# A change to a kernel

A Trainium2 kernel in raw Bass. Each change is traced through the code before it is run; then its result is given, and at the end why.

## The inputs

The reference program's inputs, by name, type and shape:

~~~text
x: float32 [3125, 256]
src: int32 [50000]
dst: int32 [50000]
edge_type_200: int32 [50000]
edge_type_8: int32 [50000]
L0_gnn_W1: float32 [256, 256]
L0_gnn_b1: float32 [256]
L0_gnn_W2: float32 [256, 256]
L0_gnn_b2: float32 [256]
L0_gnn_W3: float32 [256, 256]
L0_gnn_b3: float32 [256]
L1_gnn_weight: float32 [8, 256, 256]
L1_gnn_gamma: float32 [256]
L1_gnn_beta: float32 [256]
L2_gnn_W0_self: float32 [256, 256]
L2_gnn_W0_neigh: float32 [256, 256]
L2_gnn_b0: float32 [256]
L2_gnn_W1_self: float32 [256, 256]
L2_gnn_W1_neigh: float32 [256, 256]
L2_gnn_b1: float32 [256]
L2_gnn_W2_self: float32 [256, 256]
L2_gnn_W2_neigh: float32 [256, 256]
L2_gnn_b2: float32 [256]
L3_gnn_rel_emb: float32 [200, 256]
L3_gnn_weight_neighbor: float32 [256, 256]
L3_gnn_a: float32 [768, 1]
L3_gnn_W3: float32 [768, 768]
L3_gnn_loop_weight: float32 [256, 256]
L3_gnn_evolve_loop_weight: float32 [256, 256]
~~~

## The kernel

This version passes the check below. Parts that the changes do not touch are left out, as marked.

~~~python
import concourse.bass as bass
from concourse import mybir
from contextlib import ExitStack
F32 = mybir.dt.float32
BF16 = mybir.dt.bfloat16
F16 = mybir.dt.float16
I16 = mybir.dt.int16
I32 = mybir.dt.int32
ALU = mybir.AluOpType
ACT = mybir.ActivationFunctionType
AX = mybir.AxisListType
P = 128
N = 3125
D = 256
E = 50000
NT = -(-N // P)
# ... lines 17 to 29 left out
UN = 5
# ... lines 31 to 33 left out
        self.sem = ctx.enter_context(nc.semaphore(name))
# ... lines 35 to 38 left out
    def inc(self, ins, times=1):
# ... lines 40 to 48 left out
def edge_memory(nc, ctx, c, part):
# ... lines 50 to 62 left out
    c.xs = sb("xs", [P, UN, D])
# ... lines 64 to 66 left out
    c.bias = sb("bias", [P, 3, D])
# ... lines 68 to 79 left out
def allocate(nc, ctx, c):
    def sb(name, shape, dt=F32):
        return ctx.enter_context(nc.sbuf_tensor(name, shape, dt))
    def sem(name):
        return Count(ctx, nc, name)
# ... lines 85 to 92 left out
    c.ident = sb("ident", [P, P])
    c.ones = sb("ones", [P, P])
# ... lines 95 to 98 left out
    c.psum = [ctx.enter_context(nc.psum_tensor(f"bank{k}", [P, 512], F32)) for k in range(8)]
# ... lines 100 to 103 left out
    c.s_store = sem("stored")
# ... lines 105 to 109 left out
    c.s_scaled = sem("tile_scaled")
    c.s_tr = sem("tile_transposed")
    c.s_xt = sem("tile_xt_ready")
    c.s_lin = sem("tile_product_done")
    c.s_out = sem("tile_out_ready")
    c.s_odd = sem("odd_banks_out")
    c.s_slot = [sem(f"slot_stored{k}") for k in range(UN)]
    c.s_cols = sem("columns_staged")
    c.s_by = sem("scores_read_off")
    c.s_alpha = sem("alpha_ready")
    c.s_score = sem("scores_ready")
    c.s_rel = sem("relation_steps")
# ... lines 122 to 127 stand in the diff
    c.s_post = sem("tile_sum_ready")
    c.s_row = [sem(f"tile_loaded{k}") for k in range(2)]
    c.s_sent = [sem(f"tile_sent{k}") for k in range(2)]
    c.s_split = sem("groups_split")
    c.s_keep = sem("counts_kept")
    c.s_back = [sem(f"counts_loaded{k}") for k in range(NT // UN)]
# ... lines 134 to 138 left out
    c.planes = nc.dram_tensor("visit_planes", [6, P, NIP], F32, kind="Internal").ap()
    c.counts = nc.dram_tensor("count_matrix", [NT // UN, P, NT, UN * P], F16, kind="Internal").ap()
    c.rests = nc.dram_tensor("count_rests", [NT, P, NT * P], F16, kind="Internal").ap()
    c.xbuf = nc.dram_tensor("layer_input", [NT * P, D], F32, kind="Internal").ap()
    c.hbuf = [nc.dram_tensor(f"hidden{k}", [NT * P, D], F32, kind="Internal").ap() for k in range(2)]
    c.rec = nc.dram_tensor("edge_records", [EP, 4], I32, kind="Internal").ap()
    c.rtab = nc.dram_tensor("relation_table", [NT * P * NREL, D], F32, kind="Internal").ap()
    c.ltab = nc.dram_tensor("scored_table", [NT * P, D + 4], F32, kind="Internal").ap()
    c.tab = nc.dram_tensor("row_table", [NT * P, D], F32, kind="Internal").ap()
def phase_constants_and_planes(nc, c, p):
# ... lines 149 to 151 left out
    with nc.Block() as block:
        @block.gpsimd
        def _(pool):
# ... lines 155 to 163 left out
            ch.inc(nc.gpsimd.memset(c.ones[:, :], 1.0))
# ... lines 165 to 178 left out
        def _(dve):
# ... lines 180 to 182 left out
            ch.inc(v.tensor_scalar(c.ident[:, :], c.lane[:, :], p.part_no[:, 0:1], None, ALU.is_equal))
# ... lines 184 to 191 left out
            ch.step(v.tensor_tensor_scan(p.run[:, :, :].rearrange("p t j -> p (t j)"),
                                         p.zero[:, 0:1].broadcast_to([P, (NT + 1) * NC]), flat, 0.0,
                                         ALU.add, ALU.add))
# ... lines 195 to 198 left out
        def _(pe):
            pe.wait_ge(c.s_dve.sem, c.s_dve.n)
            nc.tensor.matmul(c.psum[0][:, 0:NT + 1], p.lower[:, :], p.cnt[:, :], start=True, stop=True)
            nc.tensor.matmul(c.psum[1][:, 0:NT + 1], c.ones[:, :], p.cnt[:, :], start=True, stop=True
                             ).then_inc(c.s_pe.sem, 1)
# ... lines 204 to 206 left out
    with nc.Block() as block:
        pe1 = c.s_pe.n
        @block.vector
        def _(dve):
# ... lines 211 to 214 left out
            ch.step(v.tensor_tensor_scan(p.base[:, 1:nb + 1], p.zero[:, 0:1].broadcast_to([P, nb]),
                                         c.psum[1][:, 0:nb], 0.0, ALU.add, ALU.add))
            ch.step(v.tensor_tensor(p.corr[:, :], p.base[:, 0:nb], c.psum[0][:, 0:nb], ALU.add))
            ch.step(v.tensor_tensor(p.corr[:, :], p.corr[:, :], p.before[:, 0:nb], ALU.subtract))
            ch.step(v.tensor_scalar(p.corr[:, :], p.corr[:, :], -1.0, None, ALU.add))
            ch.step(v.tensor_tensor(p.run[:, :, :], p.run[:, :, :],
                                    p.corr[:, :].unsqueeze(2).broadcast_to([P, nb, NC]), ALU.add))
            ch.step(v.tensor_tensor(p.run[:, :, :], p.run[:, :, :], p.inb[:, :, :], ALU.mult))
            ch.step(v.tensor_reduce(p.place[:, :], p.run[:, :, :].rearrange("p t j -> p j t"), AX.X, ALU.add))
# ... lines 224 to 227 left out
            ch.step(v.tensor_reduce(p.moved[:, 0:1], p.off[:, :], AX.X, ALU.add))
        @block.tensor
        def _(pe):
            pe.wait_ge(c.s_dve.sem, c.s_dve.n)
            nc.tensor.matmul(c.psum[2][:, 0:1], c.ones[:, :], p.moved[:, 0:1], start=True, stop=True
                             ).then_inc(c.s_pe.sem, 1)
    c.s_pe.n += 1
    with nc.Block() as block:
        dve1, pool1 = c.s_dve.n, c.s_pool.n
        @block.vector
        def _(dve):
            ch = Chain(dve, c.s_dve)
            ch.step(nc.vector.tensor_scalar(p.flag[:, 0:1], c.psum[2][:, 0:1], 1.0, None, ALU.min))
        @block.gpsimd
        def _(pool):
# ... lines 243 to 250 left out
            with pool.Else():
                with pool.Fori(0, NC) as j:
# ... lines 253 to 256 left out
                    nc.gpsimd.tensor_tensor(p.spare[:, 0:1], p.place_i[:, 0:1], p.place_i[:, 0:1], ALU.add)
# ... lines 258 to 260 left out
def phase_visits(nc, c, p):
# ... lines 262 to 266 left out
    with nc.Block() as block:
        @block.scalar
        def _(act):
            act.dma_start(tiles_view(c.xbuf), c.x[:, :, :]).then_inc(c.s_input.sem, 16)
        @block.gpsimd
        def _(pool):
            ch = Chain(pool, c.s_pool)
            ch.inc(nc.gpsimd.memset(p.last_dst[:, :], 0))
            ch.inc(nc.gpsimd.iota(p.visit_no[:, :], [[1, NIP]], base=0, channel_multiplier=0,
                                  allow_small_or_imprecise_dtypes=True))
            ch.inc(nc.gpsimd.iota(p.chunk_no[:, :], [[P, NQ]], base=0, channel_multiplier=1,
                                  allow_small_or_imprecise_dtypes=True))
        @block.sync
        def _(sp):
            sp.wait_ge(c.s_pool.sem, pool0 + 1)
            ends = c.rec.rearrange("(j e) k -> j (e k)", e=P)
            with nc.allow_non_contiguous_dma(reason="one word per chunk"):
                for q in range(NQ):
                    rows = P if q < NQ - 1 else tail
                    sp.dma_start(p.last_dst[0:rows, q:q + 1], ends[q * P:q * P + rows, 4 * (P - 1) + 1:4 * (P - 1) + 2]
                                 ).then_inc(c.s_load.sem, 16)
        @block.vector
        def _(dve):
# ... lines 290 to 301 left out
            with dve.Fori(1, NC // NLO // 2) as it:
                for s in range(2):
                    dve.wait_ge(c.s_pe.sem, pe0 + it * 2 + s)
                    onehots(it * 2 + 1 + s, (1 + s) % 2).then_inc(c.s_sel.sem, 1)
        @block.tensor
        def _(pe):
# ... lines 308 to 316 left out
            with pe.Fori(0, NC // NLO // 2) as it:
                for s in range(2):
                    pe.wait_ge(c.s_sel.sem, it * 2 + 2 + s)
# ... lines 320 to 344 left out
        def _(pe):
            pe.wait_ge(c.s_dve.sem, c.s_dve.n)
            for q in range(NQ):
                nc.tensor.matmul(c.psum[0][:, :], c.ones[:, :], p.gone[:, q, :],
                                 start=q == 0, stop=q == NQ - 1)
            ins = nc.tensor.matmul(c.psum[6][:, 0:1], c.ones[:, :], p.many[:, 0:1], start=True, stop=True)
            ins.then_inc(c.s_pe.sem, 1)
# ... lines 352 to 354 left out
        def _(dve):
            ch = Chain(dve, c.s_dve)
            v = nc.vector
            ch.inc(v.tensor_scalar(c.heavy[0:1, 0:1], c.psum[6][0:1, 0:1], 1.0, None, ALU.min))
            ch.step(v.tensor_scalar(p.chunk_row[:, :], c.psum[0][:, :], float(NC - 1), None, ALU.min))
            ch.step(v.tensor_tensor(p.tile_f[:, :], p.visit_no[:, :], p.chunk_row[:, :], ALU.subtract))
        @block.tensor
        def _(pe):
            pe.wait_ge(c.s_dve.sem, c.s_dve.n)
            for q in range(NQ):
                ins = nc.tensor.transpose(c.psum[1][:, q * P:(q + 1) * P], p.chunk_row[:, q * P:(q + 1) * P],
                                          c.ident[:, :])
            ins.then_inc(c.s_pe.sem, 1)
# ... lines 368 to 371 left out
        def _(dve):
            ch = Chain(dve, c.s_dve)
            ch.step(nc.vector.tensor_copy(p.chunk_of[:, :], c.psum[1][:, 0:NQ * P:P]))
            dve.wait_ge(c.s_fetch.sem, 16 * NQ)
            for k in range(4):
                ch.inc(nc.vector.tensor_copy(p.fetched_f[:, :, k, :],
                                             p.fetched[:, :, :].rearrange("p q (e k) -> p q e k", k=4)[:, :, :, k]))
        @block.gpsimd
        def _(pool):
            pool.wait_ge(c.s_dve.sem, dve1 + 1)
            rows = c.rec.rearrange("(j e) k -> j (e k)", e=P)
            for q in range(NQ):
                nc.gpsimd.indirect_dma_start(p.fetched[:, q, :], None, rows,
                                             bass.IndirectOffsetOnAxis(p.chunk_of[:, q:q + 1], 0)
                                             ).then_inc(c.s_fetch.sem, 16)
        @block.tensor
        def _(pe):
            pe.wait_ge(c.s_dve.sem, c.s_dve.n)
            for k in range(4):
                for q in range(NQ):
                    ins = nc.tensor.transpose(c.psum[2 + k][:, q * P:(q + 1) * P], p.fetched_f[:, q, k, :],
                                              c.ident[:, :])
            ins.then_inc(c.s_pe.sem, 1)
    c.s_pe.n += 1
    with nc.Block() as block:
# ... lines 397 to 427 left out
        def _(sp):
            sp.wait_ge(c.s_dve.sem, c.s_dve.n)
            for k, plane in enumerate((c.col_dst, p.src_plain, c.col_et)):
                sp.dma_start(c.planes[k, :, :], plane[:, :]).then_inc(c.s_store.sem, 16)
            for k, plane in enumerate((c.col_src, c.col_src8)):
                sp.dma_start(c.planes[3 + k, :, :].bitcast(I32), plane[:, :]).then_inc(c.s_store.sem, 16)
            sp.wait_ge(c.s_store.sem, c.s_store.n + 16 * 5)
            sp.wait_ge(c.s_input.sem, 16)
    c.s_store.n += 16 * 5
def phase_rsqrt(nc, c, out, inp, n):
    dve0, act0 = c.s_dve.n, c.s_scaled.n
    root, sq = c.root[:, 0:n], c.root[:, n:2 * n]
    with nc.Block() as block:
        @block.scalar
        def _(act):
            nc.scalar.activation(root, inp[:, :], ACT.Sqrt).then_inc(c.s_scaled.sem, 1)
        @block.vector
        def _(dve):
            ch = Chain(dve, c.s_dve)
            v = nc.vector
            dve.wait_ge(c.s_scaled.sem, act0 + 1)
# ... lines 449 to 474 left out
        p.before = sb("p_before", [P, NT + 2])
# ... lines 476 to 521 left out
def gather_groups(nc, c, pool, table, index, width):
    st0, mm0 = c.s_stage.n, c.s_mm.n
    def group(g, slot, first):
# ... lines 525 to 528 left out
        pool.wait_ge(c.s_stage.sem, g + (st0 + 1))
        nc.gpsimd.tensor_tensor(c.idle[:, 0:1], c.node_no[:, 0:1], c.node_no[:, 0:1], ALU.add)
# ... lines 531 to 536 left out
    with pool.Fori(1, NG // DEEP) as it:
        for slot in range(DEEP):
            group(it * DEEP + slot, slot, False)
def phase_edges(nc, c, m, table, index):
# ... lines 541 to 543 left out
    with nc.Block() as block:
        @block.gpsimd
        def _(pool):
            gather_groups(nc, c, pool, table, index, D)
        @block.vector
        def _(dve):
            def group(g, half, first):
                if not first:
# ... lines 552 to 556 left out
                if not (first and half == 0):
# ... lines 558 to 566 left out
            with dve.Fori(1, NG // 2) as it:
                for half in range(2):
                    group(it * 2 + half, half, False)
        @block.tensor
        def _(pe):
# ... lines 572 to 574 left out
            def group(g, slot, turn, first):
# ... lines 576 to 578 left out
                for j in range(GRP):
                    k = slot * GRP + j
                    pe.wait_ge(c.s_gat[k].sem, turn * 16 + (gat0[k] + 16))
                    if first and j == 0:
# ... lines 583 to 593 left out
            with pe.Fori(1, NG // DEEP) as it:
                for slot in range(DEEP):
                    group(it * DEEP + slot, slot, it, False)
        @block.scalar
        def _(act):
            for t in range(NT):
                end = act.value_load(c.ends[0:1, t:t + 1], min_val=1, max_val=NI)
                act.wait_ge(c.s_mm.sem, end + mm0)
                nc.scalar.copy(c.acc[:, t, 0:D], c.psum[0][:, 0:D]).then_inc(c.s_taken.sem, 1)
# ... lines 603 to 612 left out
        def _(sp):
            for dst, src in loads:
                sp.dma_start(dst, src).then_inc(c.s_load.sem, 16)
            sp.wait_ge(c.s_load.sem, c.s_load.n + 16 * len(loads))
# ... lines 617 to 619 left out
def each_tile(eng, body):
    with eng.Fori(0, NT // UN) as it:
        for s in range(UN):
            body(it * UN + s, s)
def tile_of(ap, t):
    return ap[:, bass.ds(t, 1), :].rearrange("p o d -> p (o d)")
def col_of(ap, t):
    return ap[:, bass.ds(t, 1)]
def phase_norm(nc, c, from_dram=None, loads=(), to_dram=None, magnitudes=False):
    groups = [slice(g * UN, (g + 1) * UN) for g in range(NT // UN)]
    row0 = [x.n for x in c.s_back]
    with nc.Block() as block:
# ... lines 632 to 642 left out
        def _(dve):
            v = nc.vector
            ch = Chain(dve, c.s_dve)
            for g, tiles in enumerate(groups):
                if from_dram is not None:
                    dve.wait_ge(c.s_back[g].sem, row0[g] + 32)
                ch.step(v.tensor_tensor(c.x[:, tiles, :], c.x[:, tiles, :], c.h[:, tiles, :], ALU.add))
# ... lines 650 to 655 left out
            ch.step(v.tensor_scalar(c.var[:, :], c.mv[:, :, 1], EPS, None, ALU.add))
# ... lines 657 to 664 left out
    with nc.Block() as block:
# ... lines 666 to 678 left out
        def _(sp):
            if to_dram is not None:
                whole = to_dram.shape[0] // P
                for g in range(len(groups)):
                    sp.wait_ge(c.s_dve.sem, dve0 + step * (g + 1))
                    tiles = slice(g * UN, min((g + 1) * UN, whole))
                    sp.dma_start(to_dram[tiles.start * P:tiles.stop * P, :].rearrange("(t p) d -> p t d", p=P),
                                 c.x[:, tiles, :]).then_inc(c.s_store.sem, 16)
                if whole < NT:
                    sp.dma_start(to_dram[whole * P:N, :], c.x[0:LAST, whole, :]).then_inc(c.s_store.sem, 16)
                sp.wait_ge(c.s_store.sem, c.s_store.n + 16 * parts)
    if to_dram is not None:
        c.s_store.n += 16 * parts
def phase_start(nc, c):
    with nc.Block() as block:
        @block.vector
        def _(dve):
            ch = Chain(dve, c.s_dve)
            ch.step(nc.vector.memset(c.x[:, NT - 1, :], 0.0))
            nc.vector.memset(c.valid[:, :], 0.0).then_inc(c.s_add.sem, 1)
        @block.gpsimd
        def _(pool):
            ch = Chain(pool, c.s_pool)
            ch.inc(nc.gpsimd.iota(c.node_no[:, :], [[0, P]], base=0, channel_multiplier=1,
                                  allow_small_or_imprecise_dtypes=True))
            ch.step(nc.gpsimd.iota(c.lane_r[:, :], [[1, R]], base=0, channel_multiplier=0,
                                   allow_small_or_imprecise_dtypes=True))
# ... lines 706 to 712 stand in the diff
    dram = c.rtab.rearrange("(n r) d -> n (r d)", r=NREL)
    with nc.Block() as block:
# ... lines 715 to 723 stand in the diff
                nc.scalar.copy(c.xt[:, s, :], banks_t[s]).then_inc(c.s_xt.sem, 1)
                if not early:
                    act.wait_ge(c.s_slot[s].sem, turn_of(t) * 16 + slot0[s])
                for q in range(0, QB, 2):
                    act.wait_ge(c.s_lin.sem, t * QB + (lin0 + q + 1))
                    nc.scalar.copy(rows[:, s, q * 512:(q + 1) * 512], c.psum[3 + q][:, :]).then_inc(c.s_out.sem, 1)
            unrolled(act, body)
        @block.vector
        def _(dve):
            def body(t, s, early):
                if not early:
                    dve.wait_ge(c.s_slot[s].sem, turn_of(t) * 16 + slot0[s])
                for q in range(1, QB, 2):
                    dve.wait_ge(c.s_lin.sem, t * QB + (lin0 + q + 1))
                    nc.vector.tensor_copy(rows[:, s, q * 512:(q + 1) * 512], c.psum[3 + q][:, :]
                                          ).then_inc(c.s_odd.sem, 1)
# ... lines 740 to 763 stand in the diff
                sp.wait_ge(c.s_out.sem, t * (QB // 2) + (out0 + QB // 2))
                sp.wait_ge(c.s_odd.sem, t * (QB // 2) + (c.s_odd.n + QB // 2))
                sp.dma_start(dram[t * P:(t + 1) * P, :], rows[:, s, :]).then_inc(c.s_slot[s].sem, 16)
            for t in range(NT):
# ... lines 768 to 774 stand in the diff
    c.s_odd.n += NT * QB // 2
    for s in c.s_slot:
        s.n += 16 * (NT // UN)
class Turn:
    now = 0
def turn_of(t):
    return Turn.now
def unrolled(eng, body):
    Turn.now = 0
    for s in range(UN):
        body(s, s, True)
    with eng.Fori(1, NT // UN) as it:
        Turn.now = it
        for s in range(UN):
            body(it * UN + s, s, False)
def phase_batch_norm(nc, c):
    groups = [slice(g * UN, (g + 1) * UN) for g in range(NT // UN)]
    def add_up(data, tiles, tail):
        for t in range(tiles.start, tiles.stop):
            ins = nc.tensor.matmul(c.psum[0][:, 0:D], tail if t == NT - 1 else c.ones[:, :], data[:, t, :],
                                   start=t == 0, stop=t == NT - 1)
        return ins
    with nc.Block() as block:
        @block.tensor
        def _(pe):
            add_up(c.accd, slice(0, NT), c.ones[:, :]).then_inc(c.s_pe.sem, 1)
        @block.vector
        def _(dve):
            ch = Chain(dve, c.s_dve)
            ch.inc(nc.vector.tensor_scalar(c.valid[:, :], c.node_no[:, :], float(LAST), None, ALU.is_lt))
    c.s_pe.n += 1
    dve0 = c.s_dve.n
    with nc.Block() as block:
        @block.gpsimd
        def _(pool):
            for tiles in groups:
                ins = nc.gpsimd.tensor_tensor(c.x[:, tiles, :], c.x[:, tiles, :],
                                              c.bias[:, 1:2, :].broadcast_to([P, UN, D]), ALU.add)
                Chain(pool, c.s_pool).inc(ins)
        @block.vector
        def _(dve):
            v = nc.vector
            ch = Chain(dve, c.s_dve)
            ch.step(v.tensor_scalar(c.mean[:, :], c.psum[0][:, 0:D], 1.0 / N, None, ALU.mult))
            for tiles in groups:
                ch.step(v.tensor_tensor(c.accd[:, tiles, :], c.accd[:, tiles, :],
                                        c.mean[:, :].unsqueeze(1).broadcast_to([P, UN, D]), ALU.subtract))
                ch.inc(v.tensor_tensor(c.h[:, tiles, :], c.accd[:, tiles, :], c.accd[:, tiles, :], ALU.mult))
        @block.tensor
        def _(pe):
            for g, tiles in enumerate(groups):
                pe.wait_ge(c.s_dve.sem, dve0 + 2 * g + 3)
                ins = add_up(c.h, tiles, c.valid[:, :])
            ins.then_inc(c.s_pe.sem, 1)
    c.s_pe.n += 1
    with nc.Block() as block:
        @block.vector
        def _(dve):
            ch = Chain(dve, c.s_dve)
            ch.step(nc.vector.tensor_scalar(c.mean[:, :], c.psum[0][:, 0:D], 1.0 / N, EPS, ALU.mult, ALU.add))
    phase_rsqrt(nc, c, c.gain, c.mean, D)
    with nc.Block() as block:
        @block.vector
        def _(dve):
            v = nc.vector
            ch = Chain(dve, c.s_dve)
            ch.step(v.tensor_tensor(c.gain[:, :], c.gain[:, :], c.bias[:, 0, :], ALU.mult))
            for tiles in groups:
                ch.inc(v.tensor_tensor(c.h[:, tiles, :], c.accd[:, tiles, :],
                                       c.gain[:, :].unsqueeze(1).broadcast_to([P, UN, D]), ALU.mult))
def transpose_relations(nc, c, m):
    rest = R - P
    for k in range(2):
        nc.tensor.transpose(c.psum[0][:, k * D:k * D + P], m.rel[:, 0, k * P:(k + 1) * P], c.ident[:, :])
        ins = nc.tensor.transpose(c.psum[0][:, k * D + P:k * D + R], m.rel[0:rest, 1, k * P:(k + 1) * P],
                                  c.ident[0:rest, 0:rest])
# ... lines 851 to 853 left out
def phase_relation_scores(nc, c, m):
    pe0, act0 = c.s_pe.n, c.s_scaled.n
# ... lines 856 to 860 left out
    with nc.Block() as block:
        @block.vector
        def _(dve):
            v = nc.vector
            ch = Chain(dve, c.s_dve)
            for q in range(6):
                ch.step(v.tensor_tensor_reduce(out=c.h[:, 4:7, :].rearrange("p t d -> p (t d)"), in0=w3[:, q, :],
                                               in1=a_row, scale=1.0, scalar=0.0, op0=ALU.mult, op1=ALU.add,
# ... lines 869 to 872 left out
        def _(pe):
            transpose_relations(nc, c, m).then_inc(c.s_pe.sem, 1)
        @block.scalar
        def _(act):
            act.wait_ge(c.s_pe.sem, pe0 + 1)
            for k in range(2):
                ins = nc.scalar.copy(m.rel_t[:, k, :], c.psum[0][:, k * D:k * D + R])
            ins.then_inc(c.s_scaled.sem, 1)
    c.s_pe.n += 1
    c.s_scaled.n += 1
    with nc.Block() as block:
        @block.tensor
        def _(pe):
            for k in range(2):
                ins = nc.tensor.matmul(c.psum[1][:, 0:R], m.wide[:, k, :], m.rel_t[:, k, :], start=k == 0, stop=k == 1)
            ins.then_inc(c.s_pe.sem, 1)
        @block.vector
        def _(dve):
            ch = Chain(dve, c.s_dve)
            dve.wait_ge(c.s_pe.sem, c.s_pe.n + 1)
            ch.inc(nc.vector.tensor_copy(m.rel_score[:, :], c.psum[1][:, 0:R]))
            ch.inc(nc.vector.memset(m.by_rel[:, NI:NIP], 0.0))
    c.s_pe.n += 1
def phase_attention_weights(nc, c, m):
    pe0, act0 = c.s_pe.n, c.s_scaled.n
# ... lines 898 to 901 left out
    with nc.Block() as block:
# ... lines 903 to 915 left out
        def _(pe):
            transpose_relations(nc, c, m).then_inc(c.s_pe.sem, 1)
            pe.wait_ge(c.s_scaled.sem, act0 + 1)
# ... lines 919 to 925 left out
        def _(act):
            act.wait_ge(c.s_pe.sem, pe0 + 1)
            for k in range(2):
                ins = nc.scalar.copy(m.rel_t[:, k, :], c.psum[0][:, k * D:k * D + R])
            ins.then_inc(c.s_scaled.sem, 1)
    c.s_pe.n += 2
    c.s_scaled.n += 1
def phase_node_scores(nc, c, m):
    tr0, xt0, lin0, out0 = (s.n for s in (c.s_tr, c.s_xt, c.s_lin, c.s_out))
    banks = [c.psum[t][:, 0:D] for t in range(4)]
    with nc.Block() as block:
        @block.scalar
        def _(act):
            for t in range(NT):
                act.wait_ge(c.s_tr.sem, tr0 + t + 1)
                if t >= 4:
                    act.wait_ge(c.s_lin.sem, lin0 + t - 3)
                nc.scalar.copy(c.xt[:, t % 4, :], banks[t % 4]).then_inc(c.s_xt.sem, 1)
        @block.tensor
        def _(pe):
            def transposes(t):
                if t >= 4:
                    pe.wait_ge(c.s_xt.sem, xt0 + t - 3)
                for k in range(2):
                    ins = nc.tensor.transpose(banks[t % 4][:, k * P:(k + 1) * P], c.x[:, t, k * P:(k + 1) * P],
                                              c.ident[:, :])
                ins.then_inc(c.s_tr.sem, 1)
            def products(t):
                bank = c.psum[4 + t % 4]
                pe.wait_ge(c.s_xt.sem, xt0 + t + 1)
                if t >= 4:
                    pe.wait_ge(c.s_out.sem, out0 + t - 3)
# ... lines 958 to 963 left out
                ins.then_inc(c.s_lin.sem, 1)
# ... lines 965 to 971 left out
        def _(dve):
            for t in range(NT):
                bank = c.psum[4 + t % 4]
                dve.wait_ge(c.s_lin.sem, lin0 + t + 1)
                nc.vector.tensor_copy(m.dst_score[:, t * P:(t + 1) * P], bank[:, 0:P])
                nc.vector.tensor_copy(c.acc[:, t, D:D + 1], bank[:, P:P + 1]).then_inc(c.s_out.sem, 1)
        @block.sync
        def _(sp):
            for g in range(NT // UN):
                tiles = slice(g * UN, (g + 1) * UN)
                sp.wait_ge(c.s_out.sem, out0 + (g + 1) * UN)
                sp.dma_start(c.ltab.rearrange("(t p) d -> p t d", p=P)[:, tiles, :], c.acc[:, tiles, 0:D + 4]
                             ).then_inc(c.s_store.sem, 16)
            sp.wait_ge(c.s_store.sem, c.s_store.n + 16 * (NT // UN))
# ... lines 986 to 988 left out
def phase_attention_edges(nc, c, m):
# ... lines 990 to 993 left out
    with nc.Block() as block:
        @block.gpsimd
        def _(pool):
            gather_groups(nc, c, pool, c.ltab, c.col_src, D + 4)
        @block.scalar
        def _(act):
            def relations(g, half, first):
                if not first:
                    act.wait_ge(c.s_mm.sem, g * GRP + (mm0 - GRP))
                for j in range(GRP):
                    nc.scalar.activation(m.rel_hot[:, half * GRP + j, :], m.lane_r[:, :], ACT.Square,
                                         bias=c.col_et[:, bass.ds(g * GRP + j, 1)]).then_inc(c.s_rel.sem, 1)
                act.wait_ge(c.s_rel.sem, g * GRP + (rel0 + GRP))
                hot = m.rel_hot[:, half * GRP:(half + 1) * GRP, :]
                nc.scalar.activation(hot, hot, ACT.Relu, bias=c.ones[:, 0:1], scale=-1.0).then_inc(c.s_hot.sem, 1)
# ... lines 1009 to 1011 left out
            def take(g, first):
                word = act.value_load(c.words[0:1, bass.ds(g, 1)], min_val=0, max_val=NT << GRP)
                with act.If((word & ((1 << GRP) - 1)) != 0):
                    tile = word >> GRP
                    for j in range(1 if first else 0, GRP):
                        begins = (word >> j) & 1
                        with act.If(begins == 1):
                            act.wait_ge(c.s_mm.sem, g * GRP + (mm0 + j))
                            into = c.acc[:, bass.ds(within_tiles(tile), 1), :].rearrange("p o d -> p (o d)")
                            nc.scalar.copy(into, c.psum[0][:, 0:D + R]).then_inc(c.s_taken.sem, 1)
# ... lines 1022 to 1034 left out
            nc.scalar.copy(c.acc[:, NT - 1, :], c.psum[0][:, 0:D + R]).then_inc(c.s_taken.sem, 1)
# ... lines 1036 to 1083 left out
        def _(pe):
            def products(j, slot, start):
                sel, k = c.sel[:, (slot % 2) * GRP + j, :], slot * GRP + j
                nc.tensor.matmul(c.psum[0][:, 0:D], sel, c.gat[:, k, 0:D], start=start, stop=False,
                                 skip_group_check=True)
                nc.tensor.matmul(c.psum[0][:, D:D + R], sel, m.rel_hot[:, (slot % 2) * GRP + j, :], start=False,
                                 stop=False, skip_group_check=True).then_inc(c.s_mm.sem, 1)
# ... lines 1091 to 1126 left out
def phase_attention_linear(nc, c, m):
    sc0, tr0, xt0, lin0, out0, dve0 = (s.n for s in (c.s_scaled, c.s_tr, c.s_xt, c.s_lin, c.s_out, c.s_dve))
    rest = R - P
    banks = [(c.psum[0], c.psum[1], c.psum[2], c.psum[3]), (c.psum[4], c.psum[5], c.psum[6], c.psum[7])]
    with nc.Block() as block:
        @block.vector
        def _(dve):
# ... lines 1134 to 1136 left out
            first = c.s_dve.n
            for t in range(NT):
                b = banks[t % 2]
                if t >= 2:
                    dve.wait_ge(c.s_tr.sem, tr0 + t - 1)
                dve.wait_ge(c.s_lin.sem, lin0 + t + 1)
                v.tensor_scalar(c.tmp[:, t % 2, :], b[2][:, 0:D], 0.0, None, ALU.max).then_inc(c.s_dve.sem, 1)
                dve.wait_ge(c.s_dve.sem, first + 2 * t + 1)
                v.scalar_tensor_tensor(c.h[:, t, :], b[3][:, 0:D], c.has_in[:, t:t + 1], c.tmp[:, t % 2, :],
                                       ALU.mult, ALU.add).then_inc(c.s_dve.sem, 1)
                dve.wait_ge(c.s_dve.sem, first + 2 * t + 2)
                v.scalar_tensor_tensor(c.h[:, t, :], b[3][:, D:2 * D], m.no_in[:, t:t + 1], c.h[:, t, :],
                                       ALU.mult, ALU.add).then_inc(c.s_out.sem, 1)
            c.s_dve.n += 2 * NT
        @block.scalar
        def _(act):
            for t in range(NT):
                b = banks[t % 2]
                if t >= 2:
                    act.wait_ge(c.s_lin.sem, lin0 + t - 1)
                act.wait_ge(c.s_tr.sem, tr0 + t + 1)
                nc.scalar.copy(m.xt3[:, t % 2, 0:2 * D], b[0][:, :])
                nc.scalar.copy(m.xt3[:, t % 2, 2 * D:3 * D], b[1][:, 0:D]).then_inc(c.s_xt.sem, 1)
        @block.tensor
        def _(pe):
            def transposes(t):
                b = banks[t % 2]
                if t >= 2:
                    pe.wait_ge(c.s_xt.sem, xt0 + t - 1)
# ... lines 1166 to 1171 left out
                ins.then_inc(c.s_tr.sem, 1)
            def products(t):
                b = banks[t % 2]
                pe.wait_ge(c.s_xt.sem, xt0 + t + 1)
                if t >= 2:
                    pe.wait_ge(c.s_out.sem, out0 + t - 1)
# ... lines 1178 to 1185 left out
                ins.then_inc(c.s_lin.sem, 1)
# ... lines 1187 to 1203 left out
def phase_build_counts(nc, c):
# ... lines 1205 to 1216 left out
    with nc.Block() as block:
        @block.sync
        def _(sp):
            for dst, k in ((col_dst, 0), (col_src, 1)):
                sp.dma_start(dst, c.planes[k, :, :]).then_inc(c.s_load.sem, 16)
            for k, (dst, src) in enumerate(counts_parts(c)):
                sp.wait_ge(c.s_taken.sem, tak0 + NB * UN * (k + 1))
                sp.dma_start(dst, src).then_inc(c.s_keep.sem, 16)
        @block.gpsimd
        def _(pool):
            nc.gpsimd.iota(lane16, [[1, NT * P]], base=0, channel_multiplier=0,
                           allow_small_or_imprecise_dtypes=True).then_inc(c.s_pool.sem, 1)
        @block.vector
        def _(dve):
            dve.wait_ge(c.s_load.sem, load0 + 32)
            dve.wait_ge(c.s_pool.sem, pool0 + 1)
            def group(g, half, first):
                if not (first and half < 2):
# ... lines 1235 to 1239 left out
                for j in range(GS):
                    if not (first and half == 0 and j < RING):
# ... lines 1242 to 1246 left out
            with dve.Fori(1, NG // 2) as it:
                for half in range(2):
                    group(it * 2 + half, half, False)
        @block.tensor
        def _(pe):
# ... lines 1252 to 1262 left out
            def products(j, half, start, ended):
# ... lines 1264 to 1271 left out
            def group(g, half, first):
# ... lines 1273 to 1275 left out
                for j in range(GS):
                    pe.wait_ge(c.s_hot.sem, g * GS + (hot0 + j + 1))
                    if first and j == 0:
                        products(j, half, True, None)
                        continue
                    begins = (word >> j) & 1
                    with pe.If(begins == 1):
                        with pe.If(heavy == 1):
                            leave_rest(within_tiles(tile))
                        products(j, half, True, tile)
                    with pe.Else():
                        products(j, half, False, None)
# ... lines 1288 to 1290 left out
            with pe.Fori(1, NG // 2) as it:
                for half in range(2):
                    group(it * 2 + half, half, False)
# ... lines 1294 to 1296 left out
        def _(act):
            heavy = act.value_load(c.heavy[0:1, 0:1], min_val=0, max_val=1)
            def bank(b, buf):
                n = min(per_bank, NT - b * per_bank)
                return nc.scalar.copy(buf[:, b * per_bank:b * per_bank + n, :],
# ... lines 1302 to 1325 left out
def phase_split(nc, c, source, loads, reload=False):
    RG = UN
    ring = c.raw[:, 1280:1280 + 2 * RG * D].rearrange("p (s t d) -> p s t d", s=2, t=RG)
    load0, dve0, pe0, act0, spl0 = (x.n for x in (c.s_load, c.s_dve, c.s_pe, c.s_scaled, c.s_split))
    row0 = [x.n for x in c.s_row]
    turns = NT // RG
    with nc.Block() as block:
# ... lines 1333 to 1344 left out
        def _(pe):
            pe.wait_ge(c.s_dve.sem, dve0 + 1)
            nc.tensor.transpose(c.psum[7][0:1, 0:P], c.biggest[:, 0:1], c.ident[:, :]).then_inc(c.s_pe.sem, 1)
            pe.wait_ge(c.s_dve.sem, dve0 + 2)
            nc.tensor.matmul(c.psum[6][:, 0:1], c.ones[0:1, :], c.biggest[0:1, 1:2], start=True, stop=True
                             ).then_inc(c.s_pe.sem, 1)
        @block.vector
        def _(dve):
# ... lines 1353 to 1361 left out
            ch.inc(v.tensor_scalar(c.scale_i[:, 1:2], c.scale_i[:, 0:1], -float(14 << 23), None, ALU.add))
            ch.step(v.tensor_scalar(c.scale_i[:, 2:3], c.scale_i[:, 0:1], -1.0, float(268 << 23), ALU.mult, ALU.add))
            for g in range(turns):
                dve.wait_ge(c.s_scaled.sem, act0 + g + 1)
# ... lines 1366 to 1369 left out
        def _(act):
            act.wait_ge(c.s_dve.sem, dve0 + 6)
            for g in range(turns):
                act.wait_ge(c.s_row[g % 2].sem, row0[g % 2] + 16 * (g // 2 + 1))
                nc.scalar.activation(c.hs[:, g * RG:(g + 1) * RG, 0:D], ring[:, g % 2, :, :], ACT.Copy,
                                     scale=c.scale_i[:, 2:3].bitcast(F32)).then_inc(c.s_scaled.sem, 1)
# ... lines 1376 to 1380 left out
    c.s_scaled.n += turns
# ... lines 1382 to 1384 left out
FIRST, CONV, CONV_LAST, SAGE, SAGE_LAST = range(5)
def phase_dense(nc, c, kind, layer, source, target):
    sage = kind in (SAGE, SAGE_LAST)
    sums = kind != FIRST
    linear = kind != CONV_LAST
    own = kind == FIRST or sage
# ... lines 1391 to 1394 left out
    bias = raw[:, 1024:1280]
    at = 1280
    row, tmp, y = ring(at, D), ring(at + 2 * D, D), ring(at + 4 * D, D)
    xt, out = ring(at + 6 * D, 2 * D), ring(at + 10 * D, D)
    scaled = tmp if kind == FIRST else row
    NK = 4 if sage else 2
    agg0, half0, post0, xs0, tr0, xt0, lin0, out0 = (x.n for x in (
        c.s_agg, c.s_half, c.s_post, c.s_scaled, c.s_tr, c.s_xt, c.s_lin, c.s_out))
# ... lines 1403 to 1408 stand in the diff
    ready, ready0 = (c.s_low, low0) if sage else (c.s_scaled, xs0)
    factor = {CONV: c.dinv, CONV_LAST: c.dinv, SAGE: c.ideg, SAGE_LAST: c.ideg, FIRST: c.dinv}[kind]
    with nc.Block() as block:
        @block.gpsimd
        def _(pool):
            if sums:
                heavy = pool.value_load(c.heavy[0:1, 0:1], min_val=0, max_val=1)
# ... lines 1416 to 1421 left out
        def _(dve):
# ... lines 1423 to 1427 left out
            def post(m):
                dve.wait_ge(c.s_half.sem, half0 + m + 1)
                if m >= 2:
                    if not linear:
                        dve.wait_ge(c.s_sent[m % 2].sem, sent0[m % 2] + 16 * (m // 2))
                    else:
                        dve.wait_ge(c.s_tr.sem if sage else c.s_scaled.sem, (tr0 if sage else xs0) + m - 1)
                v.scalar_tensor_tensor(y[:, m % 2, :], c.psum[m % 2][:, D:2 * D], c.factor[:, m:m + 1],
                                       tmp[:, m % 2, :], ALU.mult, ALU.add).then_inc(c.s_low.sem, 1)
                if not sage:
                    dve.wait_ge(c.s_low.sem, low0 + m + 1)
                    v.tensor_tensor(y[:, m % 2, :], y[:, m % 2, :], bias, ALU.add
                                    ).then_inc(c.s_post.sem, 1)
            for m in range(NT + 2):
                if sums and m < NT:
                    post(m)
                k = m - 2
                if linear and k >= 0:
                    dve.wait_ge(c.s_lin.sem, lin0 + k + 1)
# ... lines 1447 to 1455 stand in the diff
        @block.scalar
        def _(act):
            for m in range(NT + 1):
                if reload and 1 <= m + 1 < NT // UN:
                    src, dst = counts_parts(c)[m + 1]
                    act.dma_start(dst, src).then_inc(c.s_back[m + 1].sem, 16)
                if sums and m < NT:
# ... lines 1463 to 1465 left out
                    elif m >= 2:
# ... lines 1467 to 1469 left out
                if m < NT and linear and not sage:
                    if kind == FIRST:
# ... lines 1472 to 1474 left out
                    if m >= 2:
                        act.wait_ge(c.s_tr.sem, tr0 + m - 1)
                    nc.scalar.activation(scaled[:, m % 2, :], (row if kind == FIRST else y)[:, m % 2, :], ACT.Copy,
                                         scale=c.dinv[:, m:m + 1]).then_inc(c.s_scaled.sem, 1)
                k = m - 1
                if linear and k >= 0:
                    act.wait_ge(c.s_tr.sem, tr0 + k + 1)
                    if k >= 2:
                        act.wait_ge(c.s_lin.sem, lin0 + k - 1)
                    nc.scalar.copy(xt[:, k % 2, 0:NK * P], c.psum[2 + k % 2][:, 0:NK * P]).then_inc(c.s_xt.sem, 1)
        @block.tensor
        def _(pe):
            if sums:
                heavy = pe.value_load(c.heavy[0:1, 0:1], min_val=0, max_val=1)
            def aggregate(m, slot, first):
                if not first:
                    pe.wait_ge(c.s_low.sem, m + (low0 - 1))
                    pe.wait_ge(c.s_half.sem, m + (half0 - 1))
                def add(lhs, k, start=False):
                    return nc.tensor.matmul(c.psum[slot][:, :], lhs, c.hs[:, k, :], start=start, stop=False,
                                            skip_group_check=True)
                for k in range(NT - 1):
                    add(c.at[:, k, bass.ds(m * P, P)], k, k == 0)
                with pe.If(heavy == 1):
                    pe.wait_ge(c.s_rest.sem, m * 16 + (rest0 + 16))
                    for k in range(NT):
                        ins = add(c.rest[:, k * P:(k + 1) * P], k)
                    ins.then_inc(c.s_rest_used.sem, 1)
                ins = add(c.at[:, NT - 1, bass.ds(m * P, P)], NT - 1)
                if not sage:
# ... lines 1505 to 1508 left out
            def transposes(m, slot, first):
                if own and sage:
                    pe.wait_ge(c.s_row[slot].sem, row_turn(m) * 16 + row0[slot] + 16)
                pe.wait_ge(ready.sem, m + (ready0 + 1))
                if not first:
                    pe.wait_ge(c.s_xt.sem, m + (xt0 - 1))
                for k in range(NK):
                    src = (row if k < 2 else y) if sage else scaled
                    ins = nc.tensor.transpose(c.psum[2 + slot][:, k * P:(k + 1) * P],
                                              src[:, slot, (k % 2) * P:(k % 2 + 1) * P], c.ident[:, :])
                ins.then_inc(c.s_tr.sem, 1)
            def product(m, slot, first):
                pe.wait_ge(c.s_xt.sem, m + (xt0 + 1))
                if not first:
                    pe.wait_ge(c.s_out.sem, m + (out0 - 1))
# ... lines 1524 to 1533 stand in the diff
            def step(m, early):
                if sums and m < NT:
                    aggregate(m, m % 2, m < 2)
                if linear and 1 <= m <= NT:
                    transposes(m - 1, (m - 1) % 2, m - 1 < 2)
                if linear and m >= 2:
                    product(m - 2, m % 2, m - 2 < 2)
            def loop_step(base, it, s):
                m = it * 2 + (base + s)
# ... lines 1543 to 1545 left out
                if linear:
                    Turn.now = it + (base + s - 1) // 2
                    transposes(it * 2 + (base + s - 1), 1 - par, False)
                    product(it * 2 + (base + s - 2), par, False)
# ... lines 1550 to 1556 left out
            with pe.Fori(0, (NT - BASE) // 2) as it:
                for s in range(2):
                    loop_step(BASE, it, s)
# ... lines 1560 to 1562 left out
        def _(sp):
            def load(m):
                if m >= 2:
                    sp.wait_ge((c.s_tr if sage else c.s_scaled).sem, (tr0 if sage else xs0) + m - 1)
                sp.dma_start(row[:, m % 2, :], source[m * P:(m + 1) * P, :]).then_inc(c.s_row[m % 2].sem, 16)
            def send(m):
                if linear:
                    sp.wait_ge(c.s_out.sem, out0 + m + 1)
# ... lines 1571 to 1578 left out
                    load(m + 1)
                if linear and m >= 2:
                    send(m - 2)
                if not linear and m < NT:
                    send(m)
            for k in range(2):
                sp.wait_ge(c.s_sent[k].sem, sent0[k] + 16 * ((NT + 1 - k) // 2))
# ... lines 1586 to 1591 stand in the diff
            x.n += NT
        if not sage:
            c.s_post.n += NT
        c.s_dve.n += 1
    if linear:
        for x in (c.s_tr, c.s_xt, c.s_lin, c.s_out):
            x.n += NT
        if not sage:
            c.s_scaled.n += NT
# ... lines 1601 to 1608 left out
def phase_spill(nc, c, pairs):
    with nc.Block() as block:
        @block.sync
        def _(sp):
            for dst, src in pairs:
                sp.dma_start(dst, src).then_inc(c.s_store.sem, 16)
            sp.wait_ge(c.s_store.sem, c.s_store.n + 16 * len(pairs))
    c.s_store.n += 16 * len(pairs)
# ... lines 1617 to 1619 left out
    ins = c.ins
# ... lines 1621 to 1635 left out
            def _(sp):
                sp.wait_ge(c.s_keep.sem, 16 * len(counts_parts(c)))
# ... lines 1638 to 1641 left out
def layer_relations(nc, c):
    ins = c.ins
    with ExitStack() as ctx:
# ... lines 1645 to 1654 left out
        phase_norm(nc, c, (c.xbuf, c.hbuf[1]),
# ... lines 1656 to 1659 left out
                   [(c.bias[:, 0, :], row_of(ins["L1_gnn_gamma"])), (c.bias[:, 1, :], row_of(ins["L1_gnn_beta"]))])
# ... lines 1661 to 1666 left out
def layer_sage(nc, c):
    ins = c.ins
    with ExitStack() as ctx:
        dense_memory(nc, ctx, c, "sage")
        w, b = weights_view(c), bias_view(c)
        for k in range(3):
# ... lines 1673 to 1677 left out
            phase_dense(nc, c, SAGE if k < 2 else SAGE_LAST, k, source, target)
# ... lines 1679 to 1712 left out
def build(nc, ins, out, stage=3):
    c = Core()
    c.ins = ins
    with ExitStack() as ctx:
        allocate(nc, ctx, c)
        with ExitStack() as first:
            edge_memory(nc, first, c, "prep")
# ... lines 1720 to 1726 left out
def kernel(**inputs):
# ... lines 1728 to 1734 left out
    for name in inputs:
        a = _np.ascontiguousarray(inputs[name])
        arrays[f"in_{name}"] = a
        args[short.get(name, name)] = nc.dram_tensor(f"in_{name}", a.shape, _mybir.dt.from_np(a.dtype),
                                                     kind="ExternalInput").ap()
    out = nc.dram_tensor("out_0", (N, D), _mybir.dt.float32, kind="ExternalOutput").ap()
# ... lines 1741 to 1743 left out
~~~

## The check

Each version is built for the chip and then run in the instruction-level simulator with its race detector on. The run must end, and the outputs must be finite and agree with the reference within bounds. A version can fail by a data race, a semaphore race, a deadlock, NaN or inf, wrong values, a read of memory that it has not written, or a refusal by the build. The simulator fills memory that was never written with NaN and refuses most reads of bytes that still belong to an earlier tile. The race detector takes semaphore waits and drains, with what follows from them, as order. Queue order serves between TensorE's matmuls and transposes, except in the row-tile case below; on another engine it does not order a compute instruction's write after an earlier compute instruction's read, whatever the distance. It also counts as data races, when nothing orders them, two engines on one PSUM bank and 32-partition quadrant, reads included; two matmuls from different row tiles of one tiling mode into one bank and quadrant; and two Pool instructions in which different Q7 cores both read or both write the same 16 partitions, the cores being counted from each operand's start partition. A wait on an engine's compute instruction covers its earlier compute instructions. Most reads of SBUF or PSUM bytes last written under another tensor's name are refused, padding included.

## Change 1, to the kernel above

~~~diff
--- before.py
+++ after.py
@@ -122,6 +122,8 @@
     c.s_hot = sem("source_onehots_ready")
     c.s_visit = sem("visits_counted")
     c.s_taken = sem("banks_taken")
+    c.s_biased = sem("tile_biased")
+    c.s_clipped = sem("tile_clipped")
     c.s_agg = sem("tile_aggregated")
     c.s_half = sem("tile_high_part")
     c.s_low = sem("tile_low_part")
@@ -706,7 +708,7 @@
     c.s_add.n += 1
 def phase_relation_table(nc, c):
     QB = NREL * D // 512
-    sc0, tr0, xt0, lin0, out0, st0 = (s.n for s in (c.s_scaled, c.s_tr, c.s_xt, c.s_lin, c.s_out, c.s_store))
+    tr0, xt0, lin0, out0 = (s.n for s in (c.s_tr, c.s_xt, c.s_lin, c.s_out))
     slot0 = [s.n for s in c.s_slot]
     banks_t = [c.psum[s // 2][:, (s % 2) * D:(s % 2 + 1) * D] for s in range(UN)]
     rows = c.acc[:, :, :].rearrange("p t d -> p (t d)")[:, 0:UN * NREL * D].rearrange("p (s n) -> p s n", s=UN)
@@ -715,9 +717,6 @@
         @block.scalar
         def _(act):
             def body(t, s, early):
-                if not early:
-                    act.wait_ge(c.s_tr.sem, t + (tr0 + 1 - UN))
-                nc.scalar.copy(c.xs[:, s, :], tile_of(c.x, t)).then_inc(c.s_scaled.sem, 1)
                 act.wait_ge(c.s_tr.sem, t + (tr0 + 1))
                 if not early:
                     act.wait_ge(c.s_lin.sem, t * QB + (lin0 + QB * (1 - UN)))
@@ -740,24 +739,35 @@
             unrolled(dve, body)
         @block.tensor
         def _(pe):
-            def body(t, s, early):
-                pe.wait_ge(c.s_scaled.sem, t + (sc0 + 1))
+            def transposes(t, s, early):
                 if not early:
                     pe.wait_ge(c.s_xt.sem, t + (xt0 + 1 - UN))
                 for k in range(2):
-                    ins = nc.tensor.transpose(banks_t[s][:, k * P:(k + 1) * P], c.xs[:, s, k * P:(k + 1) * P],
-                                              c.ident[:, :])
+                    ins = nc.tensor.transpose(banks_t[s][:, k * P:(k + 1) * P],
+                                              tile_of(c.x, t)[:, k * P:(k + 1) * P], c.ident[:, :])
                 ins.then_inc(c.s_tr.sem, 1)
+            def products(t, s, first):
                 pe.wait_ge(c.s_xt.sem, t + (xt0 + 1))
                 for q in range(QB):
-                    if not (early and s == 0):
+                    if not first:
                         done = (c.s_out, out0) if q % 2 == 0 else (c.s_odd, c.s_odd.n)
                         pe.wait_ge(done[0].sem, t * (QB // 2) + (done[1] + q // 2 + 1 - QB // 2))
                     for k in range(2):
                         ins = nc.tensor.matmul(c.psum[3 + q][:, :], c.xt[:, s, k * P:(k + 1) * P],
                                                c.w[:, k, q * 512:(q + 1) * 512], start=k == 0, stop=k == 1)
                     ins.then_inc(c.s_lin.sem, 1)
-            unrolled(pe, body)
+            transposes(0, 0, True)
+            for t in range(UN):
+                transposes(t + 1, (t + 1) % UN, t + 1 < UN)
+                products(t, t, t == 0)
+            with pe.Fori(1, NT // UN - 1) as it:
+                for s in range(UN):
+                    transposes(it * UN + (s + 1), (s + 1) % UN, False)
+                    products(it * UN + s, s, False)
+            for t in range(NT - UN, NT):
+                if t + 1 < NT:
+                    transposes(t + 1, (t + 1) % UN, False)
+                products(t, t % UN, False)
         @block.sync
         def _(sp):
             def body(t, s, early):
@@ -768,7 +778,7 @@
                 body(t, t % UN, False)
             for s in range(UN):
                 sp.wait_ge(c.s_slot[s].sem, slot0[s] + 16 * (NT // UN))
-    for s in (c.s_scaled, c.s_tr, c.s_xt):
+    for s in (c.s_tr, c.s_xt):
         s.n += NT
     c.s_lin.n += NT * QB
     c.s_out.n += NT * QB // 2
@@ -1403,6 +1413,7 @@
     row0, sent0 = [x.n for x in c.s_row], [x.n for x in c.s_sent]
     dve0 = c.s_dve.n
     low0 = c.s_low.n
+    bias0, clip0 = c.s_biased.n, c.s_clipped.n
     rest0, used0, back0 = c.s_rest.n, c.s_rest_used.n, [x.n for x in c.s_back]
     reload = kind == SAGE and layer == 0
     BASE = 7
@@ -1447,9 +1458,14 @@
                     if k >= 2:
                         dve.wait_ge(c.s_sent[k % 2].sem, sent0[k % 2] + 16 * (k // 2))
                     p = c.psum[4 + k % 2][:, 0:D]
+                    if sage:
+                        v.tensor_tensor(out[:, k % 2, :], p, bias, ALU.add).then_inc(c.s_biased.sem, 1)
+                        dve.wait_ge(c.s_biased.sem, bias0 + k + 1)
+                        p = out[:, k % 2, :]
                     if kind == SAGE:
-                        v.tensor_scalar(out[:, k % 2, :], p, 0.0, None, ALU.max)
-                    else:
+                        v.tensor_scalar(p, p, 0.0, None, ALU.max).then_inc(c.s_clipped.sem, 1)
+                        dve.wait_ge(c.s_clipped.sem, clip0 + k + 1)
+                    elif not sage:
                         v.tensor_copy(out[:, k % 2, :], p)
                     v.tensor_reduce(c.amax[:, k:k + 1], p, AX.X, ALU.max, apply_absolute_value=True
                                     ).then_inc(c.s_out.sem, 1)
@@ -1524,10 +1540,7 @@
                 for k in range(NK):
                     ins = nc.tensor.matmul(c.psum[4 + slot][:, 0:D], xt[:, slot, k * P:(k + 1) * P],
                                            w[:, k % 2, (k // 2) * D:(k // 2 + 1) * D],
-                                           start=k == 0, stop=not sage and k == NK - 1)
-                if sage:
-                    ins = nc.tensor.matmul(c.psum[4 + slot][:, 0:D], c.ones[0:1, :], bias[0:1, :],
-                                           start=False, stop=True)
+                                           start=k == 0, stop=k == NK - 1)
                 ins.then_inc(c.s_lin.sem, 1)
             def row_turn(m):
                 return Turn.now if not isinstance(m, int) else m // 2
@@ -1586,6 +1599,10 @@
     if reload:
         for x in c.s_back:
             x.n += 16
+    if sage:
+        c.s_biased.n += NT
+    if kind == SAGE:
+        c.s_clipped.n += NT
     if sums:
         c.s_rest.n += 16 * NT
         for x in (c.s_agg, c.s_half, c.s_low, c.s_rest_used):
~~~

### Trace

1. Hunks, in order.
- Allocation: two new semaphores, `c.s_biased` and `c.s_clipped`.
- `phase_relation_table` header: drops `sc0` and `st0`, keeps `tr0, xt0, lin0, out0`.
- ACT body: drops the copy of `c.x` tile t into `c.xs[:, s, :]`, its guard on `s_tr`, and its `s_scaled` increment.
- PE body: split into `transposes` and `products`. Transposes now read `tile_of(c.x, t)` and run one tile ahead of the products, with hand-written head, loop and tail. Banks 0 to 2 (`banks_t`) and `3 + q` are touched.
- Counter epilogue: `s_scaled` no longer advances.
- `phase_dense`: reads `bias0, clip0`. For sage, DVE adds the bias into `out`, clips in place, and reduces from `out`. The K=1 bias matmul is removed and `stop` moves to the last k. `s_biased` and `s_clipped` advance at the end.

2. Names. `sc0` served only the removed PE wait, and `st0` appears in no line of the phase as printed with the diff. The slot counters still come from `slot0`. Dropping `s.n += NT` for `s_scaled` matches the removal of its only increments in this phase, so later `act0`/`xs0` bases stay true.

3. New read of `c.x` by PE. The removed ACT copy read `c.x` with no semaphore wait on its producer, so that producer had to be ordered by an earlier block. PE now reads in the same block position. Does anything in the phase write `c.x`? The printed ACT, DVE and SP bodies write `c.xt`, `rows` and DRAM only, and `rows` is a view of `c.acc`. No write competes. The operand keeps partition in dim 0 and 128 contiguous fp32 columns, so it is legal.

4. Trip counts. N = 3125 and P = 128 give NT = 25; UN = 5.
- The head issues transposes(0), then for t = 0..4: transposes(t+1), products(t). That covers transposes 1..5.
- `Fori(1, NT // UN - 1)` is it = 1..3: t = 5..19, transposes 6..20.
- The tail is t = 20..24, transposes 21..24, products to 24.
Each tile is transposed once and multiplied once, so `s_tr` and `s_lin` totals of NT and NT * QB hold.

5. Deadlock question. transposes(5) is not early (`t + 1 < UN` is false at t = 4) and waits `s_xt >= xt0 + 1`. That was already met before products(0). transposes(6) waits for xt0 + 2, met before products(1). ACT tile 5 waits `s_lin >= lin0 + QB`, met by products(0), which PE issued long before. Products(t) wait for ACT/DVE outputs of tile t-1, whose products precede them. No cycle appears.

6. Reuse of `c.xt` slots: ACT's copy of tile t waits on `t * QB + (lin0 + QB * (1 - UN))`, i.e. the products of tile t-5. This still holds with the lookahead.

7. PSUM banks of the transposes. The unchanged line is `banks_t = [c.psum[s // 2][:, (s % 2) * D:(s % 2 + 1) * D] for s in range(UN)]`. Slots 0 and 1 are the halves of bank 0; slots 2 and 3 are the halves of bank 1; slot 4 is in bank 2. Formerly transposes(t+1) came after products(t) of the same queue, and products(t) begin with `pe.wait_ge(c.s_xt.sem, t + (xt0 + 1))`. Thus the ACT copy of tile t had finished before PE wrote the next slot. That wait now sits behind transposes(t+1). Is anything else in its place?

8. First trip by hand. PE: transposes(0) writes bank 0 columns 0..255 and increments `s_tr` to tr0 + 1. Next PE runs transposes(1, 1, True): early, so it has no wait, and it writes bank 0 columns 256..511 over all 128 partitions. ACT: waits `s_tr >= tr0 + 1`, skips the early-only guard, and performs `nc.scalar.copy(c.xt[:, s, :], banks_t[s])`, reading bank 0 columns 0..255. The only edge runs from transposes(0) to the copy. Between the copy and transposes(1) there is no edge either way: ACT does not wait for tr0 + 2, and PE reaches its `s_xt` wait only in products(0), afterwards.

9. Disjoint columns do not help. The Trainium skill's page on PSUM says that TensorE and ScalarE on one bank and 32-partition quadrant at the same time collide even at disjoint columns, and that the guard must be by bank and quadrant. The check counts this as a data race.

10. Other trips. t = 1: PE writes slot 2 (bank 1) while ACT reads slot 1 (bank 0), which is separate. t = 2: PE writes slot 3 and ACT reads slot 2, both bank 1, again unordered. In the loop, at t = 7, transposes(8) waits `s_xt >= xt0 + 4`, which is tile 3's copy; it says nothing of tile 7's copy in bank 1. At t = 4, slot 0 against slot 4 is bank 0 against bank 2, so clean. The tail at t = 20 writes slot 1 beside the read of slot 0, again bank 0.

11. `phase_dense`, sage path. `v.tensor_tensor(out, p, bias, ALU.add)` has one PSUM input and one SBUF input, which is legal. Its write of `out[:, k % 2, :]` follows the `s_sent` wait for k >= 2. The clip waits for bias0 + k + 1, and the reduce for clip0 + k + 1 (SAGE) or only the former (SAGE_LAST). The chain is closed; the increments are NT per phase and `.n` follows under the same conditions.

12. Bias rows. The old matmul needed only `bias[0:1, :]`; the add needs all 128 partitions. The sage bias load is in left-out lines, so it stays undecided. PE still waits `s_out` before overwriting bank 4 + slot, and that reduce completes after the add that read PSUM.

13. Weighing. The bank conflict of steps 7 to 10 follows from printed lines and recurs in each group of five tiles, first at tiles 0 and 1. No semaphore can order it on any schedule. The unseen sage bias load is secondary, and nothing shows a build refusal or a hang. The forecast is a data race: PE's transposes of tile 1 against ACT's copy of tile 0 in PSUM bank 0.

Verdict before the run: it fails with a data race (chance of passing: 4 in 100).

### Result

The version was refused by the build.

~~~text
AssertionError: a register-held lhsT / LDWEIGHTS address is not supported with float32 operands
  line 1679, in layer_relations: phase_relation_table(nc, c)
  line 740, in phase_relation_table: @block.tensor
  line 765, in _: transposes(it * UN + (s + 1), (s + 1) % UN, False)
  line 746, in transposes: ins = nc.tensor.transpose(banks_t[s][:, k * P:(k + 1) * P],
~~~

## Trying a fix

The message refuses a float32 stationary operand whose address is in a register. Its line 765 is `transposes(it * UN + (s + 1), (s + 1) % UN, False)` inside `pe.Fori(1, NT // UN - 1)`; line 746 is the transpose. There `tile_of(c.x, t)` slices by a register. The removed ACT copy had put each tile at a fixed slot of `c.xs`; reading `c.x` directly set the refusal off. The head's integer tiles 0 to 5 built. Step 3 called the operand legal without testing its address. PE needs literal tile numbers: unrolling all 25 tiles supplies them without restoring the copy. Behind this stands the bank race of steps 7 to 10. Banks 0, 1, 0, 1, 2 separate neighbouring slots; an earlier `s_xt` wait would undo the lookahead.

~~~diff
--- before.py
+++ after.py
@@ -711,5 +711,5 @@
     tr0, xt0, lin0, out0 = (s.n for s in (c.s_tr, c.s_xt, c.s_lin, c.s_out))
     slot0 = [s.n for s in c.s_slot]
-    banks_t = [c.psum[s // 2][:, (s % 2) * D:(s % 2 + 1) * D] for s in range(UN)]
+    banks_t = [c.psum[s % 2 if s < 4 else 2][:, (s // 2 % 2) * D:(s // 2 % 2 + 1) * D] for s in range(UN)]
     rows = c.acc[:, :, :].rearrange("p t d -> p (t d)")[:, 0:UN * NREL * D].rearrange("p (s n) -> p s n", s=UN)
     dram = c.rtab.rearrange("(n r) d -> n (r d)", r=NREL)
@@ -758,15 +758,8 @@
                     ins.then_inc(c.s_lin.sem, 1)
             transposes(0, 0, True)
-            for t in range(UN):
-                transposes(t + 1, (t + 1) % UN, t + 1 < UN)
-                products(t, t, t == 0)
-            with pe.Fori(1, NT // UN - 1) as it:
-                for s in range(UN):
-                    transposes(it * UN + (s + 1), (s + 1) % UN, False)
-                    products(it * UN + s, s, False)
-            for t in range(NT - UN, NT):
+            for t in range(NT):
                 if t + 1 < NT:
-                    transposes(t + 1, (t + 1) % UN, False)
-                products(t, t % UN, False)
+                    transposes(t + 1, (t + 1) % UN, t + 1 < UN)
+                products(t, t % UN, t == 0)
         @block.sync
         def _(sp):
~~~

Every PE address in the phase is now literal, and each of the 25 tiles is still transposed and multiplied once. Before transposes(t + 1), products(t - 1) has waited for the copy of tile t - 1, so only the copy of tile t can overlap, and it reads another bank, slot 4 to slot 0 included. The counts are unchanged. The main risk is the sage bias: its left-out load likely fills all 128 partitions, but that is unseen. Chance of passing: 83 in 100.

The patched version passed the check.

The run confirms both hunks together, though the patched version was not run on a chip. Neither hunk was tested alone; the bank hunk rests on the count in the trace. The patch cures the refusal, adds no wait and keeps the direct reads of `c.x` and the lookahead. It gives up PE's `Fori`. The sentence before the run that an earlier `s_xt` wait would undo the lookahead is false: `products(t)` wait for the same copy anyway, so `transposes(t + 1)` would still stand ahead of them, and only their overlap with the ACT copy of tile t would go. The forecast's word on the sage bias load was a guess at left-out lines; the passing run is consistent with it.

## Why change 1 failed

A PE transpose computes `out = in.T @ identity` (the Trainium skill's TensorE page), so the data is the stationary operand, and the builder's own message gives the rule on its address. Before the change, `c.xs[:, s, k * P:(k + 1) * P]` had a Python integer `s` and so a fixed address; the ACT copy took the register-held read.

On a chip. The build refuses this version, so no program exists and nothing reaches a chip.

The trace in hindsight. Step 3 went wrong: it checked the shape of the access, but not how its address is held or which role it plays. Step 4 listed the `Fori` trips, yet did not note that `t` is a register there while `s` stays a Python integer. The definition of `tile_of` with `bass.ds` was there to read. Step 13's "nothing shows a build refusal" rests on that gap.

The bank finding of steps 7 to 10 recounts correctly, but no run reached it, because the build stopped first. Only the "early-only guard" of step 8 is misnamed: that guard stands under `if not early:`. Step 13's "No semaphore can order it on any schedule" is false: a wait for `s_xt` to reach xt0 + t + 1 before `transposes(t + 1)` would order it, at the price of the overlap between those transposes and the ACT copy of tile t. The patched version instead separates neighbouring slots by bank.

To carry over. When a change removes a staging copy and lets a float32 PE transpose or matmul read a loop-indexed tile directly, check whether the stationary operand's address becomes register-held inside a `Fori`. The builder refuses that, even where the same helper called with Python integers builds.
